# Vector-engine start-up sequence of the attention phase: an added transpose into an idle probability buffer

A Trainium2 kernel in raw Bass, reviewed for correctness before it was run.

## The reference

~~~python
import numpy as np
import jax
import jax.numpy as jnp
def _softmax(x, axis=-1):
    return jax.nn.softmax(x, axis=axis)
def _gelu(x):
    return jax.nn.gelu(x, approximate=True)
def _silu(x):
    return jax.nn.silu(x)
def _sigmoid(x):
    return jax.nn.sigmoid(x)
def _layernorm(x, axis=-1, eps=1e-05):
    m = jnp.mean(x, axis=axis, keepdims=True)
    v = jnp.var(x, axis=axis, keepdims=True)
    return (x - m) / jnp.sqrt(v + eps)
def _scatter_add(tgt, idx, src, axis=0):
    return tgt.at[idx].add(src)
def _segment_sum(src, seg, n):
    return jax.ops.segment_sum(src, seg, n)
kernel_name = 'mk_xattn_ffn_d1_seqx_r2_847cc9'
def setup_inputs(seed: int=0):
    np.random.seed(seed)
    _w = jnp.asarray
    def _rec_inputs():
        import jax
        import jax.numpy as jnp
        _rk = jax.random.key(seed)
        x = 0.0002417 + 0.9998 * jax.random.normal(jax.random.fold_in(_rk, 1), (8, 512, 512), jnp.float32)
        _lenS = 512 - jax.random.randint(jax.random.fold_in(_rk, 7), (8,), 0, max(1, 512 // 4) + 1, jnp.int32)
        _lenS2 = 512 - jax.random.randint(jax.random.fold_in(_rk, 8), (8,), 0, max(1, 512 // 4) + 1, jnp.int32)
        _ctx_1024P = jax.random.normal(jax.random.fold_in(_rk, 11), (8, 16, 512), jnp.float32)
        _ctx_1024c = jax.random.dirichlet(jax.random.fold_in(_rk, 511), 0.3 * jnp.ones((16,), jnp.float32), (8, 512))
        _ctx_1024t = jnp.einsum('bsk,bkd->bsd', _ctx_1024c, _ctx_1024P)
        _ctx_1024t = _ctx_1024t * jax.lax.rsqrt(jnp.mean(jnp.square(_ctx_1024t)) + 1e-12) * 0.953939
        ctx_1024 = -0.000125008 + 0.999885 * (_ctx_1024t + 0.3 * jax.random.normal(jax.random.fold_in(_rk, 611), (8, 512, 512), jnp.float32))
        _validS = jnp.arange(512)[None, :] < _lenS[:, None]
        _validS2 = jnp.arange(512)[None, :] < _lenS2[:, None]
        _causal = jnp.tril(jnp.ones((512, 512), dtype=bool))
        mask_BxSxS2_bk1 = jnp.broadcast_to(_validS2[:, None, :], (8, 512, 512))
        return (x, ctx_1024, mask_BxSxS2_bk1)
    x, ctx_1024, mask_BxSxS2_bk1 = _rec_inputs()
    def _L0_xattn_setup():
        import jax, jax.numpy as jnp
        import numpy as np
        NEG_INF = -1000000000.0
        key = jax.random.key(seed)
        kv, kk, kq, km, kw, kb = jax.random.split(key, 6)
        B, Lq, Lk, D = (8, 512, 2048, 512)
        v = jax.random.normal(kv, (B, Lk, D), dtype=jnp.float32)
        k = jax.random.normal(kk, (B, Lk, D), dtype=jnp.float32)
        q = jax.random.normal(kq, (B, Lq, D), dtype=jnp.float32)
        mask = jax.random.randint(km, (B, Lq, Lk), 0, 2) > 0
        W_merge = jax.random.normal(kw, (D, D), dtype=jnp.float32) / np.sqrt(D)
        b_merge = jax.random.normal(kb, (D,), dtype=jnp.float32) * 0.02
        return {'v': v, 'k': k, 'q': q, 'mask': mask, 'W_merge': W_merge, 'b_merge': b_merge}
    _L0_xattn_all = _L0_xattn_setup()
    _L0_xattn_in = {k: v for k, v in _L0_xattn_all.items() if k in ('W_merge', 'b_merge')}
    del _L0_xattn_all
    def _L0_ffn_setup():
        import jax, jax.numpy as jnp
        import numpy as np
        QMAX = 127.0
        def _ste_round(v):
            return v + jax.lax.stop_gradient(jnp.round(v) - v)
        def _act_fake_quant(x, clip_factor):
            scale = jax.nn.sigmoid(clip_factor) * jnp.max(jnp.abs(x)) / QMAX
            return jnp.clip(_ste_round(x / scale), -QMAX - 1.0, QMAX) * scale
        def _weight_fake_quant(w):
            scale = jnp.max(jnp.abs(w), axis=1, keepdims=True) / QMAX
            return jnp.clip(_ste_round(w / scale), -QMAX - 1.0, QMAX) * scale
        key = jax.random.key(seed)
        k1, k2, k3, k4 = jax.random.split(key, 4)
        B, S, H, I = (8, 4096, 512, 1408)
        return {'x': jax.random.normal(k1, (B, S, H), dtype=jnp.float32), 'clip_x': jnp.full((1,), 4.0, dtype=jnp.float32), 'clip_down': jnp.full((1,), 4.0, dtype=jnp.float32), 'w_gate': jax.random.normal(k2, (I, H), dtype=jnp.float32) * 0.02, 'w_up': jax.random.normal(k3, (I, H), dtype=jnp.float32) * 0.02, 'w_down': jax.random.normal(k4, (H, I), dtype=jnp.float32) * 0.02}
    _L0_ffn_all = _L0_ffn_setup()
    _L0_ffn_in = {k: v for k, v in _L0_ffn_all.items() if k in ('clip_x', 'clip_down', 'w_gate', 'w_up', 'w_down')}
    del _L0_ffn_all
    return {'x': x, 'ctx_1024': ctx_1024, 'mask_BxSxS2_bk1': mask_BxSxS2_bk1, 'L0_xattn_W_merge': _L0_xattn_in['W_merge'], 'L0_xattn_b_merge': _L0_xattn_in['b_merge'], 'L0_ffn_clip_x': _L0_ffn_in['clip_x'], 'L0_ffn_clip_down': _L0_ffn_in['clip_down'], 'L0_ffn_w_gate': _L0_ffn_in['w_gate'], 'L0_ffn_w_up': _L0_ffn_in['w_up'], 'L0_ffn_w_down': _L0_ffn_in['w_down']}
def reference(x, ctx_1024, mask_BxSxS2_bk1, L0_xattn_W_merge, L0_xattn_b_merge, L0_ffn_clip_x, L0_ffn_clip_down, L0_ffn_w_gate, L0_ffn_w_up, L0_ffn_w_down):
    import jax
    import jax.numpy as jnp
    def _L0_xattn_ref(v, k, q, mask, W_merge, b_merge):
        import jax, jax.numpy as jnp
        import numpy as np
        NEG_INF = -1000000000.0
        d_k = q.shape[-1]
        scale = 1.0 / jnp.sqrt(jnp.asarray(d_k, dtype=q.dtype))
        scores = jnp.einsum('bqd,bkd->bqk', q, k) * scale
        scores = jnp.where(mask, jnp.asarray(NEG_INF, dtype=scores.dtype), scores)
        att_map = jax.nn.softmax(scores, axis=-1)
        atted = jnp.einsum('bqk,bkd->bqd', att_map, v)
        atted = jnp.swapaxes(atted, -1, -2)
        return jnp.einsum('bdl,ol->bdo', atted, W_merge) + b_merge
    def _L0_ffn_ref(x, clip_x, clip_down, w_gate, w_up, w_down):
        import jax, jax.numpy as jnp
        import numpy as np
        QMAX = 127.0
        def _ste_round(v):
            return v + jax.lax.stop_gradient(jnp.round(v) - v)
        def _act_fake_quant(x, clip_factor):
            scale = jax.nn.sigmoid(clip_factor) * jnp.max(jnp.abs(x)) / QMAX
            return jnp.clip(_ste_round(x / scale), -QMAX - 1.0, QMAX) * scale
        def _weight_fake_quant(w):
            scale = jnp.max(jnp.abs(w), axis=1, keepdims=True) / QMAX
            return jnp.clip(_ste_round(w / scale), -QMAX - 1.0, QMAX) * scale
        xq = _act_fake_quant(x, clip_x[0])
        gate = jnp.einsum('bsh,ih->bsi', xq, _weight_fake_quant(w_gate))
        up = jnp.einsum('bsh,ih->bsi', xq, _weight_fake_quant(w_up))
        h = _act_fake_quant(jax.nn.silu(gate) * up, clip_down[0])
        return jnp.einsum('bsi,hi->bsh', h, _weight_fake_quant(w_down))
    x = x + _L0_xattn_ref(ctx_1024, ctx_1024, _layernorm(x, axis=-1), mask_BxSxS2_bk1, L0_xattn_W_merge, L0_xattn_b_merge)
    x = x + _L0_ffn_ref(_layernorm(x, axis=-1), L0_ffn_clip_x, L0_ffn_clip_down, L0_ffn_w_gate, L0_ffn_w_up, L0_ffn_w_down)
    return x
_drawn_inputs = setup_inputs
def setup_inputs(seed=0):
    import zlib
    import numpy as np
    out = dict(_drawn_inputs(seed))
    spreads = {}
    factors = {'L0_xattn_b_merge': 2.882}
    for name, (base, spread) in spreads.items():
        noise = np.random.default_rng([zlib.crc32(name.encode()), seed]).standard_normal(out[name].shape)
        drawn = base * np.exp(spread * noise) if base else spread * noise
        out[name] = jnp.asarray(drawn.astype(out[name].dtype))
    for name, factor in factors.items():
        out[name] = (out[name] * factor).astype(out[name].dtype)
    return out
~~~

## The kernel before

This version passed the check below.

Parts that the change does not touch are left out, as marked.

~~~python
from contextlib import ExitStack
import concourse.bass as bass
from concourse import mybir
F32 = mybir.dt.float32
F32R = mybir.dt.float32r
F16 = mybir.dt.float16
BF16 = mybir.dt.bfloat16
U8 = mybir.dt.uint8
I8 = mybir.dt.int8
ALU = mybir.AluOpType
ACT = mybir.ActivationFunctionType
AX_X = mybir.AxisListType.X
ALL_MAX = bass.bass_isa.ReduceOp.max
P = 128
LOWEST = -3.0e38
MASKED = -2.0 ** 100
ROUND = 12582912.0
QMAX = 127.0
EPS = 1e-5
def cross_attention_ffn(nc, x, context, mask, w_merge, b_merge, clip_x, clip_down,
                        w_gate, w_up, w_down, out):
    B, L, D = x.shape
    I = w_gate.shape[0]
    T = L // P
    NI = I // P
    SCALE = float(D) ** -0.5
# ... lines 27 to 31 left out
    x1_dram = nc.dram_tensor("x1_dram", (B, P, T * D), F32, kind="Internal").ap()
    h_dram = nc.dram_tensor("h_dram", (B, P, NI * L), F32, kind="Internal").ap()
    d_scale_dram = nc.dram_tensor("d_scale_dram", (T, P), F32, kind="Internal").ap()
    with ExitStack() as whole:
        def keep(name, shape, dt):
            return whole.enter_context(nc.sbuf_tensor(name, shape, dt))
        ident = keep("ident", [P, P], F32)
        ident16 = keep("ident16", [P, P], F16)
        gu_T = keep("gu_T", [P, 2, T, I], F16)
# ... lines 41 to 50 left out
        x_back = whole.enter_context(nc.semaphore("x_back"))
        x_free = [whole.enter_context(nc.semaphore(f"x_free{i}")) for i in range(3)]
        def attention():
            with ExitStack() as ctx:
                def sb(name, shape, dt):
                    return ctx.enter_context(nc.sbuf_tensor(name, shape, dt))
                def pb(name, shape, dt):
                    return ctx.enter_context(nc.psum_tensor(name, shape, dt))
                def sem(name):
                    return ctx.enter_context(nc.semaphore(name))
# ... lines 61 to 67 left out
                c_hi, c_lo = sb("c_hi", [P, T, D], F32R), sb("c_lo", [P, T, D], F32R)
                probs = [sb(f"probs{i}", [P, L], F32) for i in range(3)]
                p_hi, p_lo = sb("p_hi", [P, T, L], F32R), sb("p_lo", [P, T, L], F32R)
                g_hi, g_lo = sb("g_hi", [P, T, D], F32R), sb("g_lo", [P, T, D], F32R)
                wm_hi, wm_lo = sb("wm_hi", [P, T, D], F32R), sb("wm_lo", [P, T, D], F32R)
                bias = sb("bias", [P, D], F32)
                WCOLS = max(4 * D, 2 * D + I)
# ... lines 75 to 121 left out
                clip_exp, clip_add, clip_rec, clip_made = (
                    sem("clip_exp"), sem("clip_add"), sem("clip_rec"), sem("clip_made"))
                warmed, far_half = sem("warmed"), sem("far_half")
                block = ctx.enter_context(nc.Block())
                Q1_AFTER = ((), (0, 1), (2,), (3,))
                FIRST_TURNS = (0, T, 1, 2, 3, T + 1, T + 2, T + 3)
# ... lines 128 to 133 left out
                FIRST_ROWS = ((0, 1), (1, 2), (2, T))
# ... lines 135 to 253 left out
                def _(gp):
# ... lines 255 to 284 left out
                    nc.gpsimd.memset(minus_half[:], -0.5).then_inc(consts, 1)
                    nc.gpsimd.memset(ident[:], 0.0).then_inc(consts, 1)
                    gp.wait_ge(consts, 2)
                    nc.gpsimd.affine_select(out=ident[:], in_=ident[:], compare_op=ALU.not_equal, fill=1.0,
                                            base=0, pattern=[[-1, P]], channel_multiplier=1).then_inc(consts, 1)
                    gp.wait_ge(consts, 3)
                    nc.gpsimd.tensor_copy(ident16[:], ident[:]).then_inc(consts, 1)
                    first_rstd(0)
                    first_rstd(1)
# ... lines 294 to 307 left out
                def _(act):
# ... lines 309 to 316 left out
                    def exps(n, t):
                        act.wait_ge(nmaxed, T * n + t + 1)
                        nc.scalar.activation(probs[t % 3][:], probs[t % 3][:], ACT.Exp, bias=nmax[:, t:t + 1],
                                             scale=SCALE, accum_out=rsum[:, t:t + 1]).then_inc(exped, 1)
                    def probs_hi(n, t):
                        act.wait_ge(rinved, T * n + t + 1)
                        if n and t == 0:
                            act.wait_ge(g_done, T * n)
                        nc.scalar.activation(p_hi[:, t, :], probs[t % 3][:], ACT.Copy,
                                             scale=rinv[:, t:t + 1]).then_inc(p_hid, 1)
                    def mixed_hi(n, k):
# ... lines 328 to 346 left out
                                act.wait_ge(c0_in[t], 16)
                        nc.scalar.activation(c_hi[:], cx[n % 2][:], ACT.Copy).then_inc(c_hid, 1)
                    def weights_round(n):
                        act.wait_ge(w_inved, through(n, parts))
                        if n:
                            act.wait_ge(w16, n)
                        for g in range(2):
                            for i in gu_tiles(n):
                                cols = gu_columns(n, g, i)
                                nc.scalar.activation(w8[:, cols], wst[:, cols], ACT.Copy,
                                                     scale=gu_inv[:, g, i:i + 1]).then_inc(w_rounded, 1)
                        if n % 2:
                            r, cols = down_tile(n), down_columns(n)
                            nc.scalar.activation(w8[:, cols], wst[:, cols], ACT.Copy,
                                                 scale=d_inv[:, r:r + 1]).then_inc(w_rounded, 1)
                    act.wait_ge(consts, 4)
                    nc.scalar.activation(expc[:, 0:1], minus_half[:, 0:1], ACT.Exp).then_inc(warmed, 1)
                    for g in FIRST_TURNS[:T + 1]:
                        transposed_hi(0, g)
                    norm1(0, 1)
                    transposed_hi(0, T + 1)
                    norm1(0, 2)
                    norm1(0, 3)
                    for n in range(B):
                        last, start = n == B - 1, n == 0
                        for t in range(T):
                            exps(n, t)
                            if start:
                                if t < 2:
                                    transposed_hi(0, T + 2 + t)
                                probs_hi(n, t)
                                for k in ((0,), (1,), (2, 3), ())[t]:
                                    merge_hi(k)
                            elif t:
                                probs_hi(n, t - 1)
                        if not start:
                            probs_hi(n, T - 1)
                        if not last:
                            for k in range(T):
                                transposed_hi(n + 1, k)
                                if not start:
                                    norm1(n + 1, k)
                        if start:
                            for t in range(T):
                                norm1(n + 1, t)
                        context_hi(n)
                        for k in range(T):
                            if start:
                                mixed_hi(n, k)
                                for g in Q1_AFTER[k]:
                                    transposed_hi(n + 1, T + g)
                            else:
                                if not last:
                                    transposed_hi(n + 1, T + k)
                                mixed_hi(n, k)
                        weights_round(n)
                        if start:
                            act.wait_ge(const_in, 48)
                            act.wait_ge(warmed, 1)
                            nc.scalar.activation(expc[:], clips[:], ACT.Exp, scale=-1.0).then_inc(clip_exp, 1)
                @block.vector
                def _(dve):
                    def transposed_lo(n, g):
                        dve.wait_ge(t_hi, turns(n, g))
                        hi, lo = (cT_hi, cT_lo) if g < T else (qT_hi, qT_lo)
                        r = slice(g % T * P, (g % T + 1) * P)
                        nc.vector.tensor_tensor(lo[:, :, r], turn_bank(n, g)[:].rearrange("p (h l) -> p h l", h=T),
                                                hi[:, :, r].bitcast(F32), ALU.subtract).then_inc(t_lo, 1)
                    def merge_lo(k):
                        dve.wait_ge(wm_hid, k + 1)
                        nc.vector.tensor_tensor(wm_lo[:, k, :], merge_bank(k)[:], wm_hi[:, k, :].bitcast(F32),
                                                ALU.subtract).then_inc(wm_ready, 1)
                    def first_stats(k):
                        a, b = FIRST_ROWS[k]
                        for t in range(a, b):
                            dve.wait_ge(x0_in[t], 16)
                            nc.vector.bn_stats(st1[:, t, :], xs[0][:, t, :]).then_inc(stat1, 1)
                        for t in range(a, b):
                            dve.wait_ge(stat1, t + 1)
                            nc.vector.bn_aggr(mv1[:, t, :], st1[:, t, :]).then_inc(mean1, 1)
                        dve.wait_ge(mean1, b)
                        nc.vector.tensor_scalar_add(ve1[:, a:b], mv1[:, a:b, 1], EPS).then_inc(var1, 1)
                    def first_bias(k):
                        a, b = FIRST_ROWS[k]
                        dve.wait_ge(rstd1_made, k + 1)
                        nc.vector.scalar_tensor_tensor(nmr1[:, a:b], mv1[:, a:b, 0], -1.0, rstd1[:, a:b], ALU.mult,
                                                       ALU.mult).then_inc(nmr1_made, 1)
                    def row_stats1(n, a, b):
                        if a == 0:
                            dve.wait_ge(x_in[n % 3], loads_of_x(n))
                        for t in range(a, b):
                            nc.vector.bn_stats(st1[:, t, :], xs[n % 3][:, t, :]).then_inc(stat1, 1)
                        if b < T:
                            return
                        dve.wait_ge(stat1, T * (n + 1))
                        for t in range(T):
                            nc.vector.bn_aggr(mv1[:, t, :], st1[:, t, :]).then_inc(mean1, 1)
                        dve.wait_ge(mean1, T * (n + 1))
                        nc.vector.tensor_scalar_add(ve1[:], mv1[:, :, 1], EPS).then_inc(var1, 1)
                    def row_bias1(n):
                        dve.wait_ge(rstd1_made, n + 3)
                        dve.wait_ge(q_ready, T * n)
                        nc.vector.scalar_tensor_tensor(nmr1[:], mv1[:, :, 0], -1.0, rstd1[:], ALU.mult,
                                                       ALU.mult).then_inc(nmr1_made, 1)
                    def mask_and_max(n, t):
                        dve.wait_ge(s_done, T * n + t + 1)
                        if n == 0 or t == 0:
                            dve.wait_ge(mneg_made, T + n if n else t + 1)
                        if t >= 3:
                            dve.wait_ge(p_ready, T * n + t - 2)
                        nc.vector.tensor_tensor_reduce(
                            out=probs[t % 3][:], in0=mm[t][:], in1=mneg[:, t, :], scale=1.0, scalar=LOWEST,
                            op0=ALU.add, op1=ALU.max, accum_out=rmax[:, t:t + 1]).then_inc(masked, 1)
                        dve.wait_ge(masked, T * n + t + 1)
                        nc.vector.tensor_scalar(nmax[:, t:t + 1], rmax[:, t:t + 1], -SCALE, None,
                                                ALU.mult).then_inc(nmaxed, 1)
                    def invert_sum(n, t):
                        dve.wait_ge(exped, T * n + t + 1)
                        nc.vector.reciprocal(rinv[:, t:t + 1], rsum[:, t:t + 1]).then_inc(rinved, 1)
                    def probs_lo(n, t):
                        dve.wait_ge(p_hid, T * n + t + 1)
                        nc.vector.scalar_tensor_tensor(p_lo[:, t, :], probs[t % 3][:], rinv[:, t:t + 1],
                                                       p_hi[:, t, :].bitcast(F32), ALU.mult,
                                                       ALU.subtract).then_inc(p_ready, 1)
                    def add_residual(m, k):
                        dve.wait_ge(o_done, T * m + k + 1)
                        dve.wait_ge(resid_ready, T * m + k + 1)
                        nc.vector.tensor_tensor_reduce(
                            out=xs[m % 3][:, k, :], in0=mm[k][:], in1=xs[m % 3][:, k, :], scale=1.0, scalar=LOWEST,
                            op0=ALU.add, op1=ALU.max, accum_out=ln2[:, m, 2 * T + k:2 * T + k + 1]).then_inc(x1_made, 1)
                    def row_stats2(m, k):
                        dve.wait_ge(x1_made, T * m + k + 1)
                        nc.vector.bn_stats(st2[:, k, :], xs[m % 3][:, k, :]).then_inc(stat2, 1)
                    def row_min2(m, k):
                        nc.vector.tensor_reduce(ln2[:, m, 3 * T + k:3 * T + k + 1], xs[m % 3][:, k, :], AX_X,
                                                ALU.min).then_inc(min2, 1)
                    def means(m):
                        return ln2[:, m, 0:2 * T].rearrange("p (t two) -> p t two", two=2)
                    def aggregate2(m, k):
                        dve.wait_ge(stat2, T * m + k + 1)
                        nc.vector.bn_aggr(ln2[:, m, 2 * k:2 * k + 2], st2[:, k, :]).then_inc(row2_made, 1)
                    def variances2(m):
                        dve.wait_ge(row2_made, T * (m + 1))
                        nc.vector.tensor_scalar_add(ve2[:, m, :], means(m)[:, :, 1], EPS).then_inc(var2, 1)
                    def mixed_lo(n, k):
                        dve.wait_ge(g_hid, T * n + k + 1)
                        nc.vector.tensor_tensor(g_lo[:, k, :], mm[k][:], g_hi[:, k, :].bitcast(F32),
                                                ALU.subtract).then_inc(g_ready, 1)
                    def weights_scale(n):
                        dve.wait_ge(w_in, through(n, w_loads))
                        tiles, before = gu_tiles(n), through(n - 1, parts)
                        if len(tiles):
                            some = slice(tiles[0], tiles[-1] + 1)
                            nc.vector.tensor_reduce(
                                gu_amax[:, :, some],
                                wst[:, 0:2 * len(tiles) * D].rearrange("p (g t d) -> p g t d", g=2, d=D),
                                AX_X, ALU.max, apply_absolute_value=True).then_inc(w_maxed, 1)
                        if n % 2:
                            r = down_tile(n)
                            nc.vector.tensor_reduce(d_amax[:, r:r + 1], wst[:, down_columns(n)], AX_X, ALU.max,
                                                    apply_absolute_value=True).then_inc(w_maxed, 1)
                        if len(tiles):
                            dve.wait_ge(w_maxed, before + 1)
                            nc.vector.tensor_scalar(gu_scale[:, :, some], gu_amax[:, :, some], 1.0 / QMAX, None,
                                                    ALU.mult).then_inc(w_step, 1)
                        if n % 2:
                            dve.wait_ge(w_maxed, through(n, parts))
                            nc.vector.tensor_scalar(d_step[:, r:r + 1], d_amax[:, r:r + 1], 1.0 / QMAX, None,
                                                    ALU.mult).then_inc(w_step, 1)
                        if len(tiles):
                            dve.wait_ge(w_step, before + 1)
                            nc.vector.reciprocal(gu_inv[:, :, some], gu_scale[:, :, some]).then_inc(w_inved, 1)
                        if n % 2:
                            dve.wait_ge(w_step, through(n, parts))
                            nc.vector.reciprocal(d_inv[:, r:r + 1], d_step[:, r:r + 1]).then_inc(w_inved, 1)
                    def weights16(n):
                        dve.wait_ge(w_rounded, through(n, rounds))
                        cols = slice(0, w_columns(n))
                        nc.vector.tensor_copy(wst16[:, cols], w8[:, cols]).then_inc(w16, 1)
                    def clip_factors():
                        dve.wait_ge(clip_exp, 1)
                        nc.vector.tensor_scalar_add(expc[:], expc[:], 1.0).then_inc(clip_add, 1)
                        dve.wait_ge(clip_add, 1)
                        nc.vector.reciprocal(sig127[:], expc[:]).then_inc(clip_rec, 1)
                        dve.wait_ge(clip_rec, 1)
                        nc.vector.tensor_scalar(sig127[:], sig127[:], 1.0 / QMAX, None, ALU.mult).then_inc(clip_made, 1)
                    def early_distances():
                        mean = ln2[:, 0:B - 1, 0:2 * T].rearrange("p b (t two) -> p b t two", two=2)[:, :, :, 0]
                        high, low = (a[:].rearrange("p (b t) -> p b t", t=T) for a in (far, far2))
                        dve.wait_ge(min2, T * (B - 1))
                        nc.vector.tensor_tensor(high, ln2[:, 0:B - 1, 2 * T:3 * T], mean, ALU.subtract).then_inc(far_half, 1)
                        nc.vector.tensor_tensor(low, mean, ln2[:, 0:B - 1, 3 * T:4 * T], ALU.subtract).then_inc(far_half, 1)
                        dve.wait_ge(far_half, 2)
                        nc.vector.tensor_tensor(far[:], far[:], far2[:], ALU.max).then_inc(far_half, 1)
                        dve.wait_ge(far_half, 3)
                        dve.wait_ge(rstd2_made, B - 1)
                        nc.vector.tensor_tensor(high, high, ln2[:, 0:B - 1, 4 * T:5 * T], ALU.mult).then_inc(far_half, 1)
                        dve.wait_ge(far_half, 4)
                        nc.vector.tensor_reduce(far_end[:, T:T + 1], far[:], AX_X, ALU.max).then_inc(far_half, 1)
                    dve.wait_ge(consts, 4)
                    first_stats(0)
                    first_bias(0)
                    dve.wait_ge(nmr1_made, 1)
                    nc.vector.tensor_scalar(qn[:, 0, :], xs[0][:, 0, :], rstd1[:, 0:1], nmr1[:, 0:1],
                                            ALU.mult, ALU.add).then_inc(q_ready, 1)
                    transposed_lo(0, 0)
                    transposed_lo(0, T)
                    first_stats(1)
                    for g in (1, 2, 3):
                        transposed_lo(0, g)
                    first_bias(1)
                    first_stats(2)
                    first_bias(2)
                    transposed_lo(0, T + 1)
                    for n in range(B):
                        last, start = n == B - 1, n == 0
                        if not start:
                            weights16(n - 1)
                        for t in range(T):
                            mask_and_max(n, t)
                            if start:
                                if t:
                                    probs_lo(n, t - 1)
                                    for k in ((0,), (1,), (2, 3))[t - 1]:
                                        merge_lo(k)
                                invert_sum(n, t)
                                if t < 2:
                                    transposed_lo(0, T + 2 + t)
                            elif t:
                                invert_sum(n, t - 1)
                                if t < 3 and not last:
                                    row_stats1(n + 1, 2 * t - 2, 2 * t)
                                probs_lo(n, t - 1)
                        if start:
                            probs_lo(n, T - 1)
                            row_stats1(n + 1, 0, T)
                            transposed_lo(n + 1, 0)
                            row_bias1(n + 1)
                            for k in range(1, T):
                                transposed_lo(n + 1, k)
                        else:
                            invert_sum(n, T - 1)
                            if not last:
                                row_bias1(n + 1)
                            probs_lo(n, T - 1)
                            for k in range(T):
                                if not last:
                                    transposed_lo(n + 1, k)
                                add_residual(n - 1, k)
                                row_stats2(n - 1, k)
                                row_min2(n - 1, k)
                        weights_scale(n)
                        for k in range(T):
                            if start:
                                mixed_lo(n, k)
                                for g in Q1_AFTER[k]:
                                    transposed_lo(n + 1, T + g)
                            else:
                                if not last:
                                    transposed_lo(n + 1, T + k)
                                mixed_lo(n, k)
                        if start:
                            clip_factors()
                        else:
                            for k in range(T):
                                aggregate2(n - 1, k)
                            variances2(n - 1)
                    weights16(B - 1)
                    early_distances()
                    for k in range(T):
                        add_residual(B - 1, k)
                        row_stats2(B - 1, k)
                        if k:
                            row_min2(B - 1, k - 1)
                            aggregate2(B - 1, k - 1)
                    aggregate2(B - 1, T - 1)
                    variances2(B - 1)
                    row_min2(B - 1, T - 1)
                    nc.vector.tensor_tensor(far_end[:, 0:T], ln2[:, B - 1, 2 * T:3 * T], means(B - 1)[:, :, 0],
                                            ALU.subtract).then_inc(far_half, 1)
                    dve.wait_ge(min2, T * B)
                    nc.vector.tensor_tensor(far_low[:], means(B - 1)[:, :, 0], ln2[:, B - 1, 3 * T:4 * T],
                                            ALU.subtract).then_inc(far_half, 1)
                    dve.wait_ge(far_half, 7)
                    nc.vector.tensor_tensor(far_end[:, 0:T], far_end[:, 0:T], far_low[:], ALU.max).then_inc(far_half, 1)
                @block.tensor
                def _(pe):
                    def transposes(n, g):
                        if g < T:
                            if n == 0:
                                pe.wait_ge(c0_in[g], 16)
                            else:
                                pe.wait_ge(c_in[n % 2], c_loaded(n))
                                if n == 1:
                                    pe.wait_ge(wm_ready, (0, T, 2, 3)[g])
                            src = cx[n % 2]
                        else:
                            pe.wait_ge(q_ready, T * n + g - T + 1)
                            if n:
                                pe.wait_ge(t_lo, turns(n, g - T))
                            elif g == 2 * T - 1:
                                pe.wait_ge(t_lo, turns(n, 0))
                            src = qn
                        for h in range(T):
                            last = nc.tensor.transpose(turn_bank(n, g)[:, h * P:(h + 1) * P],
                                                       src[:, g % T, h * P:(h + 1) * P], ident[:])
                        last.then_inc(t_done, 1)
                    def product(bank, a_hi, a_lo, b_hi, b_lo, m, done, split=None, before=0, turn=None):
                        cols = slice(m * P, (m + 1) * P)
                        for t in range(T):
                            if turn is not None and t == T // 2:
                                transposes(0, turn)
                            if m == 0 and split is not None:
                                pe.wait_ge(split, before + t + 1)
                            nc.tensor.matmul(bank[:], a_hi[:, t, cols], b_hi[:, t, :], start=t == 0, stop=False)
                            nc.tensor.matmul(bank[:], a_hi[:, t, cols], b_lo[:, t, :], start=False, stop=False)
                            last = nc.tensor.matmul(bank[:], a_lo[:, t, cols], b_hi[:, t, :], start=False,
                                                    stop=t == T - 1)
                        last.then_inc(done, 1)
                    def scores(n, k):
                        if n:
                            pe.wait_ge(g_ready, T * (n - 1) + k + 1)
                        pe.wait_ge(t_lo, max(turns(n, T + k), turns(n, T - 1)))
                        product(mm[k], qT_hi, qT_lo, cT_hi, cT_lo, k, s_done,
                                turn=T + k + 1 if n == 0 and k < T - 1 else None)
                    def merged(m, k):
                        if k == 0:
                            pe.wait_ge(c_ready, m + 1)
                        if m < B - 1:
                            pe.wait_ge(masked, T * (m + 1) + k + 1)
                        product(mm[k], c_hi, c_lo, g_hi, g_lo, k, o_done, g_ready, T * m)
                    def mixed(n, k):
                        if n:
                            pe.wait_ge(x1_made, T * (n - 1) + k + 1)
                        elif k == 0:
                            pe.wait_ge(wm_ready, T)
                        product(mm[k], p_hi, p_lo, wm_hi, wm_lo, k, g_done, p_ready, T * n)
                    def merge_transpose(k):
                        if k == 0:
                            pe.wait_ge(wm_in, 16)
                        elif k == T - 1:
                            pe.wait_ge(wm_ready, 1)
                        for o in range(T):
                            last = nc.tensor.transpose(merge_bank(k)[:, o * P:(o + 1) * P],
                                                       xs[2][:, o, k * P:(k + 1) * P], ident[:])
                        last.then_inc(wm_done, 1)
                    pe.wait_ge(consts, 4)
                    for g in FIRST_TURNS[:T + 1]:
                        transposes(0, g)
                    for n in range(B):
                        last, start = n == B - 1, n == 0
                        for k in range(T):
                            scores(n, k)
                            if start:
                                for g in ((0,), (1,), (2, 3), ())[k]:
                                    merge_transpose(g)
                        for k in range(T):
                            if not last:
                                transposes(n + 1, k)
                            if not start:
                                merged(n - 1, k)
                        for k in range(T):
                            if start:
                                mixed(n, k)
                                for g in Q1_AFTER[k]:
                                    transposes(n + 1, T + g)
                            else:
                                if not last:
                                    transposes(n + 1, T + k)
                                mixed(n, k)
                    for k in range(T):
                        merged(B - 1, k)
        def ffn():
            SLOTS = 5
            SPILL = B - SLOTS
            MAXED = ((0, 2, 4), (2, 4, 5), (4, 6, 7), (6, 8, 8), (8, NI - 1, NI - 1), (NI - 1, NI, NI - 1))
            NM = len(MAXED)
            PIECES = ((0, 1), (1, 3), (3, 6), (6, NI))
            NP = len(PIECES)
            with ExitStack() as ctx:
                def sb(name, shape, dt):
                    return ctx.enter_context(nc.sbuf_tensor(name, shape, dt))
                def pb(name, shape, dt):
                    return ctx.enter_context(nc.psum_tensor(name, shape, dt))
                def sem(name):
                    return ctx.enter_context(nc.semaphore(name))
                hid = sb("hid", [P, SLOTS + 1, NI * L], F32)
                scratch = hid[:, SLOTS, :].bitcast(F16)
                xi = scratch[:, 0:T * D].rearrange("p (t d) -> p t d", t=T)
                xT = [scratch[:, (1 + i) * T * D:(2 + i) * T * D].rearrange("p (h l) -> p h l", h=T) for i in range(2)]
                silu = [scratch[:, 3 * T * D + 2 * i * L:3 * T * D + 2 * (i + 1) * L].bitcast(F32) for i in range(3)]
                hq = [gu_T[:, i].rearrange("p h i -> p (h i)").rearrange("p (i l) -> p i l", l=L) for i in range(2)]
                xr = [xq, x1]
                SILU_AT = [i % 2 for i in range(NI - 1)] + [(NI - 1) % 2 if NI % 2 == 0 else 2]
                y8 = sb("y8", [P, T, D], I8)
                h8 = sb("h8", [P, NI, L], I8)
                rest = hid[:, SLOTS, :]
                ring = [xq, x1, *(rest[:, i * T * D:(i + 1) * T * D].rearrange("p (t d) -> p t d", t=T) for i in range(2))]
                yd = rest[:, 2 * T * D:2 * T * D + 3 * D].rearrange("p (t d) -> p t d", t=3)
                done0 = sb("done0", [P, 1], F32)
                q_mul = sb("q_mul", [P, B * T], F32)
# ... lines 748 to 1005 left out
                def _(pe):
# ... lines 1007 to 1032 left out
                    pe.wait_ge(top_made, 1)
                    nc.tensor.transpose(tp[0][0:1, 0:P], tops[:], ident[:]).then_inc(top_turned, 1)
                    pe.wait_ge(top_spread, 1)
                    nc.tensor.transpose(tp[1][:, 0:1], top_row[:], ident[0:1, 0:1]).then_inc(top_back, 1)
                    turn(0, 0)
                    def step(b, p):
# ... lines 1039 to 1064 left out
_INS = ['x', 'ctx_1024', 'mask_BxSxS2_bk1', 'L0_xattn_W_merge', 'L0_xattn_b_merge', 'L0_ffn_clip_x',
        'L0_ffn_clip_down', 'L0_ffn_w_gate', 'L0_ffn_w_up', 'L0_ffn_w_down']
_OUTS = [((8, 512, 512), 'float32')]
def kernel(**inputs):
# ... lines 1069 to 1074 left out
    for name in _INS:
        a = _np.ascontiguousarray(inputs[name])
        arrays[f"in_{name}_dram"] = a
        args.append(nc.dram_tensor(f"in_{name}_dram", a.shape, _mybir.dt.from_np(a.dtype), kind="ExternalInput").ap())
    for i, (shape, dtype) in enumerate(_OUTS):
        dt = _mybir.dt.from_np(_np.dtype(dtype))
        args.append(nc.dram_tensor(f"out_{i}_dram", shape, dt, kind="ExternalOutput").ap())
# ... lines 1082 to 1086 left out
~~~

## The change

Before the first layer-norm statistics, the vector engine runs one transpose of the identity into `probs[2]`, a buffer that stays idle until the third score tile of batch 0. It exercises the engine's transpose path while the first loads of `x` are still arriving. The result is scratch: the masking step overwrites all of it before anything reads it. Completion is counted on `far_half`, a semaphore that is already allocated and otherwise used only near the end of the phase.

~~~diff
--- before.py
+++ after.py
@@ -543,8 +543,9 @@
                         nc.vector.tensor_tensor(high, high, ln2[:, 0:B - 1, 4 * T:5 * T], ALU.mult).then_inc(far_half, 1)
                         dve.wait_ge(far_half, 4)
                         nc.vector.tensor_reduce(far_end[:, T:T + 1], far[:], AX_X, ALU.max).then_inc(far_half, 1)
                     dve.wait_ge(consts, 4)
+                    nc.vector.transpose(probs[2][:, 0:P], ident[:]).then_inc(far_half, 1)
                     first_stats(0)
                     first_bias(0)
                     dve.wait_ge(nmr1_made, 1)
                     nc.vector.tensor_scalar(qn[:, 0, :], xs[0][:, 0, :], rstd1[:, 0:1], nmr1[:, 0:1],
~~~

## The check

The check is the build for the chip, then a run in the instruction-level simulator with its race detector on. The run must end, and the outputs must be finite and agree with the reference within bounds. The ways it can end:

A. it passes
B. a data race: two accesses to the same memory (SBUF, PSUM or DRAM) that nothing orders, a PSUM bank conflict among them
C. a semaphore race: a wait that different increments can meet, or an increment or clear that is not ordered with a wait and can change what the wait sees
D. deadlock or hang: instructions wait on each other for ever, whether the build finds the cycle, the simulator stops, or the run times out
E. NaN or inf turns up in an output or on the way
F. wrong values: finite, but they differ from the reference by more than the check allows
G. a read of memory that was never written or still holds another tile's data, or an access out of bounds
H. the build refuses the kernel: no space, an operand or instruction that the hardware rules do not allow, or a check of the builder such as low-precision accumulation
I. the chip stops the program with an error

## The review, before the run

**Operands.** `ident` is complete when it is read. The line above is `dve.wait_ge(consts, 4)`, and gpsimd gives the fourth increment after the `affine_select` and the `ident16` copy. Source and destination are both F32 SBUF operands of 128×128, starting at partition 0. The Trainium skill (VectorE: DVE Perf Modes) says this engine transposes independent 32×32 blocks. The result is therefore not a full transpose in general, but for an identity the two agree and nothing reads the result. A refusal of F32 by the builder is possible but unlikely.

**`probs[2]`.** The first real user is `mask_and_max(0, 2)`, which rewrites the whole tile on the same engine. In between, the engine waits on `stat1`, `mean1` and other completions of later vector instructions. If vector instructions complete in order, this write-after-write is closed. ACT reads the tile only after `nmaxed`. No uninitialised read and no wrong value comes from here.

**`far_half`.** This place deserves the least trust. The other uses shown are in `early_distances` and the tail, and every threshold there is an absolute count.

Before the change the increments were:
- `high` subtract 1, `low` subtract 2, wait 2
- in-place max 3, wait 3
- multiply 4, wait 4
- reduce 5
- `far_end` subtract 6, `far_low` subtract 7, wait 7
- final max 8

Each wait demanded every increment issued so far.

The transpose adds one increment at the start, and no threshold moves. The counts become transpose 1, `high` 2, `low` 3, max 4, multiply 5, reduce 6, `far_end` 7, `far_low` 8. Consequences:
- `dve.wait_ge(far_half, 2)` passes once `high` is done. The max that follows reads `far2[:]`, whose writer `low` gives count 3. Nothing waits for that writer.
- `dve.wait_ge(far_half, 3)` then covers `low` but not the max. The multiply reads and rewrites `high`, a view of `far`, which the max writes in place. `dve.wait_ge(rstd2_made, B - 1)` concerns an earlier result and does not order them.
- `dve.wait_ge(far_half, 4)` covers the max but not the multiply. The reduce reads `far[:]` while the multiply may still be writing.
- `dve.wait_ge(far_half, 7)` passes at `far_end`'s subtract, so the final max reads `far_low[:]` before its writer is known to be done.

These are four read-after-write pairs on one engine without a covering wait. The same skill page reports that the drain between vector instructions does not make such a read safe; stale values were measured. The kernel treats it as a rule as well: `row_stats2` waits on `x1_made`, `clip_factors` waits on `clip_add` and `clip_rec`, and `mask_and_max` waits on `masked`. All of these are vector-to-vector waits. A race detector that made those waits necessary will report the pair on `far2`.

**Semaphore race.** All increments of `far_half` come from one in-order queue, so the n-th increment is a known instruction. The version that passed already waits below the issued count: `first_stats(2)` issues two `bn_stats` and then waits for `stat1` to reach 3. That pattern is accepted, so the shifted waits are well defined. They simply name the wrong instruction.

**Deadlock.** Every threshold is reached earlier than before, so no wait can starve.

**Values.** If the simulator executes each vector instruction's effect in program order, the numbers stay right. The damage would show as an ordering report, not as a mismatch. `far` and `far_end` appear to feed the activation-quantisation range, so a stale read on the chip could alter that scale.

**Bounds and PSUM.** The 128-column slice lies inside the 512-column tile, and the new instruction touches no PSUM bank.

Chances: A 8%, B 77%, C 5%, D 1%, E 1%, F 2%, G 1%, H 4%, I 1%.

Forecast: B

## The result

The version failed with a data race.

~~~text
RaceCondition: Single-core race (core 0)
READ(far2) without proper synchronization with prior op WRITE(far2) which is DVE instruction #539, but this READ is only synchronized with DVE instructions through #538.
Prior Instruction I-1840 : DVE TensorTensor out=[dt.float32@far2_set:[[28, 128], [1, 28]]] in=[dt.float32@ln2_set:[[160, 128], [20, 7], [2, 4]], dt.float32@ln2_set+12:[[160, 128], [20, 7], [1, 4]]] op=AluOpType.subtract  update:S[far_half]++1
Current Instruction I-1842 : DVE TensorTensor wait:S[far_half]>=2 out=[dt.float32@far_set:[[28, 128], [1, 28]]] in=[dt.float32@far_set:[[28, 128], [1, 28]], dt.float32@far2_set:[[28, 128], [1, 28]]] op=AluOpType.max  update:S[far_half]++1
~~~

## The repair

A later version passed the same check. Against the failing version:

~~~diff
--- before.py
+++ after.py
@@ -538,19 +538,19 @@
                         nc.vector.tensor_tensor(low, mean, ln2[:, 0:B - 1, 3 * T:4 * T], ALU.subtract).then_inc(far_half, 1)
                         dve.wait_ge(far_half, 2)
                         nc.vector.tensor_tensor(far[:], far[:], far2[:], ALU.max).then_inc(far_half, 1)
                         dve.wait_ge(far_half, 3)
                         dve.wait_ge(rstd2_made, B - 1)
                         nc.vector.tensor_tensor(high, high, ln2[:, 0:B - 1, 4 * T:5 * T], ALU.mult).then_inc(far_half, 1)
                         dve.wait_ge(far_half, 4)
                         nc.vector.tensor_reduce(far_end[:, T:T + 1], far[:], AX_X, ALU.max).then_inc(far_half, 1)
                     dve.wait_ge(consts, 4)
-                    nc.vector.transpose(probs[2][:, 0:P], ident[:]).then_inc(far_half, 1)
+                    nc.vector.transpose(probs[2][:, 0:P], ident[:]).then_inc(clip_made, 1)
                     first_stats(0)
                     first_bias(0)
                     dve.wait_ge(nmr1_made, 1)
                     nc.vector.tensor_scalar(qn[:, 0, :], xs[0][:, 0, :], rstd1[:, 0:1], nmr1[:, 0:1],
                                             ALU.mult, ALU.add).then_inc(q_ready, 1)
                     transposed_lo(0, 0)
                     transposed_lo(0, T)
                     first_stats(1)
                     for g in (1, 2, 3):
~~~

## Why

**The fault.** The added line `nc.vector.transpose(probs[2][:, 0:P], ident[:]).then_inc(far_half, 1)` gives `far_half` one increment at the start of the vector program. Every later wait on `far_half` in the printed code compares against an absolute count, and none of them was raised.

In `early_distances`, the version that passed counts the `high` subtract as 1 and the `low` subtract as 2. `dve.wait_ge(far_half, 2)` therefore covered both before the maximum of `far` and `far2`. With the transpose as count 1, `high` brings the count to 2 and `low` to 3. The same wait now passes once `high` has completed, while `low`, the writer of `far2`, may still be running.

**The message.** I-1840 is the `low` subtract. Its second input is `ln2_set+12`, which is column `3 * T` with T = 4, and its output is `far2_set`. I-1842 is the maximum: it carries `wait:S[far_half]>=2` and reads `far_set` and `far2_set`.

The tool counts the `far2` write as DVE instruction #539 and finds the read synchronized only through #538. Since `high` is issued immediately before `low`, #538 is `high`. This also explains why the message names `far2` and not `far`: the write of `far` by `high` is covered.

**Further places.** By the same arithmetic three more waits are one short.
- `dve.wait_ge(far_half, 3)` no longer covers the maximum, whose result the multiply reads.
- `dve.wait_ge(far_half, 4)` no longer covers the multiply before the reduce.
- `dve.wait_ge(far_half, 7)` no longer covers the write of `far_low` before the last maximum.

The report names only the first pair, so the other three rest on counting.

**The repair.** One line differs: the transpose now ends in `.then_inc(clip_made, 1)`. In the printed code `far_half` is again incremented only by the distance instructions. Its counts return to 1 and 2 for the subtracts, 3, 4 and 5 for the next three instructions, and 6 and 7 for the last two subtracts. Each wait again covers every increment issued before it.

This cures the fault. The missing orderings are real orderings once more, and nothing is hidden from the detector. The surrounding lines of `early_distances` in that diff are unchanged context. The transpose, its operands and its place are also the same, so none of them caused the failure.

**What is not settled.** `clip_made` now receives two increments, one from the transpose and one from the end of `clip_factors`. No wait on it stands in the printed lines. If a left-out line waited for it to reach 1, that wait could pass too early. The repaired version passed the check, but the printed code does not show whether such a wait exists.

An alternative is to leave the transpose on `far_half` and raise the thresholds 2, 3, 4 and 7 to 3, 4, 5 and 8 (not run). That too assumes that no left-out line waits on `far_half`.

## On a chip

Harm is possible on a chip: the Trainium skill (VectorE: DVE Perf Modes) reports stale same-engine reads between two consecutive vector instructions with no semaphore between them, and the `far2` write and the maximum are consecutive vector instructions whose one wait in between is met once `high` is done, so it does not cover the `far2` write. The cases measured there have other shapes and operands, and this kernel was not run on a chip, so how often and how much of `far2` would be stale is not shown.

## The review in hindsight

The review was right. The step that decided it was writing out the `far_half` counts before and after the change, and then asking which instruction each threshold now names. It concluded that `dve.wait_ge(far_half, 2)` "passes once `high` is done" and that the reader of `far2[:]` is left without a wait on its writer. That is the pair the tool reported.

Two further steps kept the choice on B. It noted that the kernel puts waits between dependent vector instructions elsewhere, as in `clip_factors`, so one in-order engine was not taken as protection. It also compared the shifted waits with `first_stats(2)`, which already waits below the number of increments issued in a version that passed, and so set the semaphore race aside.

The other three pairs it lists follow from the same count, but the run did not report them. No real flaw shows in the reasoning that led to the forecast.

## What to carry to other kernels

When an instruction is given an increment on an existing semaphore, list every wait on that semaphore in program order and recount which instruction each threshold now names. An extra increment of 1 ahead of absolute `wait_ge` thresholds lets each of those waits pass one increment early; the thresholds are reached sooner, so no hang points to the mistake, and where a wait had demanded every increment issued so far, the last writer is left uncovered. A vector instruction that reads what an earlier one on the same engine wrote still needs a wait that covers that write, or an explicit drain, between them: the race detector demanded such an ordering here, and the Trainium skill reports stale reads between consecutive instructions without a semaphore.
